# A change to a kernel

A Trainium2 kernel in Tile for eight cores. Each change is traced through the code before it is run; then its result is given, and at the end why.

## The reference

~~~python
import numpy as np
import jax
import jax.numpy as jnp
def _softmax(x, axis=-1):
    return jax.nn.softmax(x, axis=axis)
def _gelu(x):
    return jax.nn.gelu(x, approximate=True)
def _silu(x):
    return jax.nn.silu(x)
def _sigmoid(x):
    return jax.nn.sigmoid(x)
def _layernorm(x, axis=-1, eps=1e-05):
    m = jnp.mean(x, axis=axis, keepdims=True)
    v = jnp.var(x, axis=axis, keepdims=True)
    return (x - m) / jnp.sqrt(v + eps)
def _scatter_add(tgt, idx, src, axis=0):
    return tgt.at[idx].add(src)
def _segment_sum(src, seg, n):
    return jax.ops.segment_sum(src, seg, n)
kernel_name = 'mk_macaron_d1_jaxref_r4_137a34'
def setup_float32(seed: int=0):
    np.random.seed(seed)
    _w = jnp.asarray
    def _L0_attn_setup():
        import jax, jax.numpy as jnp
        import numpy as np
        B, N, C = (4, 1370, 256)
        H, DH = (16, C // 16)
        N_ROPE = 1369
        def _rotate_half(x):
            x1, x2 = jnp.split(x, 2, axis=-1)
            return jnp.concatenate([-x2, x1], axis=-1)
        def _rope_apply(x, sin, cos):
            return x * cos + _rotate_half(x) * sin
        key = jax.random.key(0)
        ks = jax.random.split(key, 7)
        return {'x': jax.random.normal(ks[0], (B, N, C), dtype=jnp.float32), 'sin': jax.random.normal(ks[1], (N_ROPE, DH), dtype=jnp.float32), 'cos': jax.random.normal(ks[2], (N_ROPE, DH), dtype=jnp.float32), 'w_qkv': jax.random.normal(ks[3], (C, 3 * C), dtype=jnp.float32) * C ** (-0.5), 'b_qkv': jax.random.normal(ks[4], (3 * C,), dtype=jnp.float32) * 0.02, 'w_proj': jax.random.normal(ks[5], (C, C), dtype=jnp.float32) * C ** (-0.5), 'b_proj': jax.random.normal(ks[6], (C,), dtype=jnp.float32) * 0.02}
    _L0_attn_in = _L0_attn_setup()
    def _L0_ffn_setup():
        import jax, jax.numpy as jnp
        import numpy as np
        B, T, D, F_FF, E, TOP_K = (8, 512, 256, 1024, 8, 2)
        CAP_FACTOR = 1.25
        key = jax.random.key(0)
        ks = jax.random.split(key, 7)
        s = 0.02
        return {'x': jax.random.normal(ks[0], (B, T, D), dtype=jnp.float32), 'w_router': jax.random.normal(ks[1], (D, E), dtype=jnp.float32) * s, 'b_router': jnp.zeros((E,), dtype=jnp.float32), 'w1': jax.random.normal(ks[2], (E, D, F_FF), dtype=jnp.float32) * s, 'b1': jnp.zeros((E, F_FF), dtype=jnp.float32), 'w2': jax.random.normal(ks[3], (E, F_FF, D), dtype=jnp.float32) * s, 'b2': jnp.zeros((E, D), dtype=jnp.float32)}
    _L0_ffn_in = _L0_ffn_setup()
    _d = {'L0_attn_x': _L0_attn_in['x'], 'L0_attn_sin': _L0_attn_in['sin'], 'L0_attn_cos': _L0_attn_in['cos'], 'L0_attn_w_qkv': _L0_attn_in['w_qkv'], 'L0_attn_b_qkv': _L0_attn_in['b_qkv'], 'L0_attn_w_proj': _L0_attn_in['w_proj'], 'L0_attn_b_proj': _L0_attn_in['b_proj'], 'L0_ffn_w_router': _L0_ffn_in['w_router'], 'L0_ffn_b_router': _L0_ffn_in['b_router'], 'L0_ffn_w1': _L0_ffn_in['w1'], 'L0_ffn_b1': _L0_ffn_in['b1'], 'L0_ffn_w2': _L0_ffn_in['w2'], 'L0_ffn_b2': _L0_ffn_in['b2']}
    _x0 = _d['L0_attn_x']
    _d['L0_attn_x'] = jax.random.normal(jax.random.fold_in(jax.random.key(0), 1), (2, 2048, 256), dtype=_x0.dtype)
    del _x0
    return _d
def reference_float32(L0_attn_x, L0_attn_sin, L0_attn_cos, L0_attn_w_qkv, L0_attn_b_qkv, L0_attn_w_proj, L0_attn_b_proj, L0_ffn_w_router, L0_ffn_b_router, L0_ffn_w1, L0_ffn_b1, L0_ffn_w2, L0_ffn_b2):
    def _L0_attn_ref(x, sin, cos, w_qkv, b_qkv, w_proj, b_proj):
        import jax, jax.numpy as jnp
        import numpy as np
        B, N, C = (4, 1370, 256)
        H, DH = (16, C // 16)
        N_ROPE = 1369
        def _rotate_half(x):
            x1, x2 = jnp.split(x, 2, axis=-1)
            return jnp.concatenate([-x2, x1], axis=-1)
        def _rope_apply(x, sin, cos):
            return x * cos + _rotate_half(x) * sin
        b, n, c = x.shape
        qkv = (x @ w_qkv + b_qkv).reshape(b, n, 3, H, DH).transpose(2, 0, 3, 1, 4)
        q, k, v = (qkv[0], qkv[1], qkv[2])
        prefix = n - sin.shape[-2]
        q = jnp.concatenate([q[:, :, :prefix, :], _rope_apply(q[:, :, prefix:, :], sin, cos)], axis=-2)
        k = jnp.concatenate([k[:, :, :prefix, :], _rope_apply(k[:, :, prefix:, :], sin, cos)], axis=-2)
        scale = 1.0 / jnp.sqrt(jnp.asarray(DH, dtype=x.dtype))
        attn = jnp.einsum('bhqd,bhkd->bhqk', q, k) * scale
        attn = jax.nn.softmax(attn, axis=-1)
        out = jnp.einsum('bhqk,bhkd->bhqd', attn, v)
        out = out.transpose(0, 2, 1, 3).reshape(b, n, c)
        return out @ w_proj + b_proj
    def _L0_ffn_ref(x, w_router, b_router, w1, b1, w2, b2):
        import jax, jax.numpy as jnp
        import numpy as np
        B, T, D, F_FF, E, TOP_K = (8, 512, 256, 1024, 8, 2)
        CAP_FACTOR = 1.25
        b, t, d = x.shape
        n = b * t
        e = w_router.shape[1]
        xf = x.reshape(n, d)
        logits = xf.astype(jnp.float32) @ w_router + b_router
        gates = jax.nn.softmax(logits, axis=-1)
        topv, topi = jax.lax.top_k(gates, TOP_K)
        cap = max(1, int(CAP_FACTOR * n / e))
        e_flat = topi.reshape(-1)
        g_flat = topv.reshape(-1)
        tok = jnp.repeat(jnp.arange(n), TOP_K)
        onehot = jax.nn.one_hot(e_flat, e, dtype=jnp.int32)
        pos = jnp.cumsum(onehot, axis=0)[jnp.arange(n * TOP_K), e_flat] - 1
        keep = pos < cap
        posc = jnp.minimum(pos, cap - 1)
        buf = jnp.zeros((e, cap, d), x.dtype).at[e_flat, posc].add(jnp.where(keep[:, None], xf[tok], 0.0))
        h = jax.nn.gelu(jnp.einsum('ecd,edf->ecf', buf, w1) + b1[:, None, :], approximate=False)
        out = jnp.einsum('ecf,efd->ecd', h, w2) + b2[:, None, :]
        og = out[e_flat, posc]
        w = jnp.where(keep, g_flat, 0.0).astype(x.dtype)
        y = jnp.zeros((n, d), x.dtype).at[tok].add(w[:, None] * og)
        ws = jnp.zeros((n,), x.dtype).at[tok].add(w)
        y = jnp.where((ws > 0.0)[:, None], y / jnp.maximum(ws, 1e-06)[:, None], y)
        return y.reshape(b, t, d)
    x = L0_attn_x
    x = x + 0.5 * _L0_ffn_ref(_layernorm(x, axis=-1), L0_ffn_w_router, L0_ffn_b_router, L0_ffn_w1, L0_ffn_b1, L0_ffn_w2, L0_ffn_b2)
    x = x + _L0_attn_ref(_layernorm(x, axis=-1), L0_attn_sin, L0_attn_cos, L0_attn_w_qkv, L0_attn_b_qkv, L0_attn_w_proj, L0_attn_b_proj)
    x = x + 0.5 * _L0_ffn_ref(_layernorm(x, axis=-1), L0_ffn_w_router, L0_ffn_b_router, L0_ffn_w1, L0_ffn_b1, L0_ffn_w2, L0_ffn_b2)
    return x
_drawn_inputs = setup_float32
def setup_float32(seed=0):
    import zlib
    import numpy as np
    out = dict(_drawn_inputs(seed))
    spreads = {'L0_ffn_b_router': (0.0, 0.1), 'L0_ffn_b1': (0.0, 0.318), 'L0_ffn_b2': (0.0, 0.1)}
    factors = {}
    for name, (base, spread) in spreads.items():
        noise = np.random.default_rng([zlib.crc32(name.encode()), seed]).standard_normal(out[name].shape)
        drawn = base * np.exp(spread * noise) if base else spread * noise
        out[name] = jnp.asarray(drawn.astype(out[name].dtype))
    for name, factor in factors.items():
        out[name] = (out[name] * factor).astype(out[name].dtype)
    return out
def setup_inputs():
    return {k: jnp.asarray(v).astype(jnp.bfloat16) for k, v in setup_float32(0).items()}
def reference(**inputs):
    out = reference_float32(**{k: v.astype(jnp.float32) for k, v in inputs.items()})
    return jax.tree.map(lambda v: v.astype(jnp.bfloat16), out)
~~~

## The kernel

This version passes the check below. Parts that the changes do not touch are left out, as marked.

~~~python
import numpy as np
import ml_dtypes
import concourse.bass as bass
from concourse import mybir
from concourse.kernels.custom_comms.mesh import tile_mesh_allgather_device, tile_mesh_alltoall_device
from contextlib import nullcontext
from concourse.libnrt import PhysicalAddress, get_dma_mask_from_physical, logical_to_physical_core_id
BF = mybir.dt.bfloat16
F32 = mybir.dt.float32
U32 = mybir.dt.uint32
ALU = mybir.AluOpType
ACTF = mybir.ActivationFunctionType
AX = mybir.AxisListType
GROUPS = [list(range(8))]
CAP = 640
def input_shard_spec():
    return {}
NS = 112
# ... lines 19 to 22 left out
def _consts():
    p = np.arange(128)
    ident = np.eye(128)
    ustrict = (p[:, None] < p[None, :]).astype(np.float32)
    ones = np.ones((128, 128))
# ... lines 28 to 31 left out
    return np.concatenate([ident, ustrict, ones, perm, bsel], axis=1).astype(ml_dtypes.bfloat16)
def kernel(tc, ins, outs):
    nc = tc.nc
    x, out = ins["L0_attn_x"][:], outs[0][:]
    V, A, P, T, SP = nc.vector, nc.scalar, nc.gpsimd, nc.tensor, nc.sync
# ... lines 37 to 39 left out
    sm_d = nc.inline_tensor(np.concatenate([np.tile(np.arange(8.0), (128, 4)), np.eye(128)[:, 0:8], (rows < 16)[:, None], ((rows == 16) | (rows == 17))[:, None]], axis=1).astype(np.float32), name="cio8")
    iota_d = nc.inline_tensor(np.repeat(np.arange(1.0, NS + 1), 8)[None, :].astype(ml_dtypes.bfloat16), name="ciota")
    pre_d = nc.inline_tensor(np.concatenate([np.ones((679, 16)), np.zeros((679, 16))], axis=1).astype(ml_dtypes.bfloat16), name="cpre")
    mk_d = nc.inline_tensor((np.arange(8)[None, :] < np.arange(8)[:, None]).astype(ml_dtypes.bfloat16), name="mkc")
    with (
        tc.sbuf_pool(name="w", bufs=1) as wp,
        tc.sbuf_pool(name="sb", bufs=1) as sb,
        tc.sbuf_pool(name="rot", bufs=2) as rp,
        tc.sbuf_pool(name="pp", bufs=4) as ppool,
        tc.psum_pool(name="big", bufs=3) as big,
        tc.psum_pool(name="acc", bufs=2) as accp,
        tc.tile_pool(name="dram", bufs=1, space=bass.MemoryType.DRAM) as dp,
        tc.manual_schedule(engines={ENG_PE, mybir.EngineType.SP}),
    ):
        def ps_big(dtype=F32):
            return big.tile([128, 1024], dtype, name="psb", tag="big")
        def ps_acc():
            return accp.tile([128, 512], F32, name="psa", tag="acc")
        xb = sb.tile([128, 4, 256], BF, name="xb")
        xv = x.rearrange("b n d -> (b n) d").rearrange("(i p c) d -> c p i d", c=8, p=128)
        SP.dma_start(out=xb[:], in_=xv[bass.ds(pid, 1)].squeeze(0))
        wrb = wp.tile([128, 2, 8], BF, name="wrb")
        A.dma_start(out=wrb[:], in_=ins["L0_ffn_w_router"][:].rearrange("(k p) e -> p k e", p=128))
        cb = wp.tile([128, 520], BF, name="cb")
        A.dma_start(out=cb[:], in_=cb_d[:, :])
        ident, ustrict, ones, perm = (cb[:, k * 128:(k + 1) * 128] for k in range(4))
        bsel = cb[:, 512:520]
        identf = wp.tile([128, 128], F32, name="identf")
        P.tensor_copy(out=identf[:], in_=ident)
        brt = wp.tile([128, 8], BF, name="brt")
        A.dma_start(out=brt[:], in_=ins["L0_ffn_b_router"][:].partition_broadcast(128))
        io8 = wp.tile([128, 42], F32, name="io8")
        A.dma_start(out=io8[:], in_=sm_d[:, :])
        iota8 = io8[:, 0:32].rearrange("p (i e) -> p i e", e=8)
        id8f, qrows, mrows = io8[0:8, 32:40], io8[:, 40:41], io8[:, 41:42]
        maskc = wp.tile([128, 8], BF, name="maskc")
        SP.dma_start(out=maskc[:], in_=mk_d[bass.ds(pid, 1), :].squeeze(0).partition_broadcast(128))
        iotaE = wp.tile([128, NS, 8], BF, name="iotaE")
        SP.dma_start(out=iotaE[:].rearrange("p s e -> p (s e)"), in_=iota_d[0, :].partition_broadcast(128))
# ... lines 79 to 82 left out
        def load_expert(e, gate=None):
            d = SP.dma_start(out=w1t[e], in_=ins["L0_ffn_w1"][e].rearrange("(k p) f -> p k f", p=128))
            if gate is not None:
                tc.add_manual_dep(d.ins, gate.ins.name, mybir.DependencyInfo(mybir.DependencyClass.Sync, mybir.DependencyReason.DATA), reason="weights behind the choice exchange")
            SP.dma_start(out=w2t[e], in_=ins["L0_ffn_w2"][e].rearrange("(c p) d -> p c d", p=128))
        b1r = wp.tile([64, 128], BF, name="b1r")
        b2t = wp.tile([128, 8, 256], BF, name="b2t")
        wqkv = wp.tile([128, 2, 768], BF, name="wqkv")
        bqkv = wp.tile([1, 768], BF, name="bqkv")
        bpt = wp.tile([1, 256], BF, name="bpt")
        wpj = wp.tile([128, 4, 256], BF, name="wpj")
        csd = dp.tile([2048, 32], BF, name="csd")
        csn = wp.tile([128, 2, 32], BF, name="csn")
        SP.dma_start(out=b1r[:], in_=ins["L0_ffn_b1"][:].rearrange("e (c f) -> (e c) f", c=8))
        load_expert(0)
        SS = sb.tile([128, 8192], BF, name="SS")
        b2r = SS[0:1, 0:2048]
        SP.dma_start(out=b2r, in_=ins["L0_ffn_b2"][:].rearrange("e d -> (e d)").unsqueeze(0))
# ... lines 101 to 115 stand in the diff
            wpv = ins["L0_attn_w_proj"][:].rearrange("(g h d) c -> h d g c", g=4, h=4)
            for h in range(4):
                SP.dma_start(out=wpj[32 * h:32 * h + 16, :, :], in_=wpv[h])
        mhalf = wp.tile([128, 4], F32, name="mhalf")
        P.memset(mhalf[:], -0.5)
        P.memset(wpj[:], 0.0)
        v1all = sb.tile([128, 2, 8, 4, 32], BF, name="v1all", tag="v1all")
        P.memset(v1all[:], 1.0)
        S, Sw = (SS[:, o_:o_ + 4096].rearrange("p (i s e) -> p i s e", i=4, e=8) for o_ in (0, 4096))
        P.memset(Sw[:, :, NS:128, :], 0.0)
        def warm(n, src):
            w = ps_big()
            for _ in range(n):
                T.matmul(w[:, 0:512], lhsT=src[:, 0:128], rhs=src[:, 0:512], start=True, stop=True)
        zt = wp.tile([128, 512], BF, name="zt")
        V.memset(zt[:], 0.0)
        warm(7, zt)
        pcs0 = ps_acc()
        for k in range(2):
            T.matmul(pcs0[:, 0:8], lhsT=ones, rhs=wrb[:, k, :], start=(k == 0), stop=(k == 1))
        wc = wp.tile([128, 2, 8], F32, name="wc")
        V.scalar_tensor_tensor(out=wc[:], in0=pcs0[:, 0:8].unsqueeze(1).to_broadcast([128, 2, 8]), scalar=-1.0 / 256, in1=wrb[:], op0=ALU.mult, op1=ALU.add)
        wch = wp.tile([128, 2, 8], BF, name="wch")
        V.tensor_copy(out=wch[:], in_=wc[:])
        wcl = wp.tile([128, 2, 8], BF, name="wcl")
        V.tensor_tensor(out=wcl[:], in0=wc[:], in1=wch[:], op=ALU.subtract)
        def stats(src, i, mv):
            st = rp.tile([128, 6], F32, name="st", tag="st")
            V.bn_stats(out=st[:], in_=src[:, i, :])
            V.bn_aggr(out=mv[:, i, :], in_=st[:])
        def rstd(mv, rs, sl):
            n = len(range(*sl.indices(4)))
            V.tensor_scalar(out=rs[:, sl], in0=mv[:, sl, 1], scalar1=1e-5, scalar2=None, op0=ALU.add)
            P.tensor_tensor(out=rs[:, sl], in0=rs[:, sl], in1=mhalf[:, 0:n], op=ALU.pow)
        class St:
            pass
        def alloc_state(nm):
# ... lines 153 to 159 stand in the diff
            parts = []
            for j, i in enumerate(tl):
                def one(k, j=j, i=i, hold={}):
                    if k == 0:
                        hold[j] = ps_acc()
                    T.transpose(out=hold[j][:, k * 128:(k + 1) * 128], in_=src[:, i, k * 128:(k + 1) * 128], identity=identf[:])
                    if k == 1:
                        cps[j](out=xt[:, j * 256:(j + 1) * 256], in_=hold[j][:, 0:256])
                parts += [lambda one=one: one(0), lambda one=one: one(1)]
            return parts
        def front_a(s, src, tl, wide, cps):
            n = len(tl)
            xt = sb.tile([128, n * 256], F32 if wide else BF, name="xt", tag=f"xt{n}")
            if wide:
                for f_ in wide_parts(src, tl, xt, cps):
                    f_()
            else:
                pt = ps_big(BF)
                for j, i in enumerate(tl):
                    for k in range(2):
                        T.transpose(out=pt[:, (j * 2 + k) * 128:(j * 2 + k + 1) * 128], in_=src[:, i, k * 128:(k + 1) * 128], identity=ident)
                for q, cp in enumerate(cps):
                    cp(out=xt[:, q * n * 128:(q + 1) * n * 128], in_=pt[:, q * n * 128:(q + 1) * n * 128])
            for i in tl:
                stats(src, i, s.mv)
            rstd(s.mv, s.rs, slice(tl[0], tl[-1] + 1, tl[1] - tl[0]))
            return xt
        def logit_parts(n, xt, ws, pl):
            seq = [(w_, k) for w_ in ws for k in range(2)]
            def one(j, q):
                w_, k = seq[q]
                T.matmul(pl[:, j * 8:(j + 1) * 8], lhsT=xt[:, (j * 2 + k) * 128:(j * 2 + k + 1) * 128], rhs=w_[:, k, :], start=(q == 0), stop=(q == len(seq) - 1))
            return [lambda j=j, q=q: one(j, q) for j in range(n) for q in range(len(seq))]
        def front_b(s, tl, xt, wide, pl=None):
            n = len(tl)
            sl = slice(tl[0], tl[-1] + 1, tl[1] - tl[0])
            if pl is None:
                pl = ps_acc()
                for f_ in logit_parts(n, xt, (wc,) if wide else (wch, wcl), pl):
                    f_()
            lg, mx, ix = s.lg, s.mx, s.ix
            sh = [128, n, 8]
            V.tensor_tensor(out=lg[:, sl, :], in0=pl[:, 0:8 * n].rearrange("p (i e) -> p i e", e=8), in1=s.rs[:, sl].unsqueeze(2).to_broadcast(sh), op=ALU.mult)
            V.tensor_tensor(out=lg[:, sl, :], in0=lg[:, sl, :], in1=brt[:].unsqueeze(1).to_broadcast(sh), op=ALU.add)
            for i in tl:
                V.max(out=mx[:, i, :], in_=lg[:, i, :])
            for i in tl:
                V.max_index(out=ix[:, i, :], in_max=mx[:, i, :], in_values=lg[:, i, :])
            V.tensor_copy(out=s.ixf[:, sl, :], in_=ix[:, sl, 0:2])
# ... lines 209 to 215 stand in the diff
            def after(ins, what):
# ... lines 217 to 238 stand in the diff
            pbs = [ps_big(), ps_big()]
# ... lines 240 to 246 stand in the diff
            for i in range(4):
                last_sw[0] = (V if i < 2 else P).tensor_tensor(out=Sw[:, i, 0:NS], in0=S[:, i, 0:NS], in1=wb[:, i:i + 1, :].to_broadcast([128, NS, 8]), op=ALU.mult)
            ST = sb.tile([128, 4, 8, 128], BF, name="ST", tag="ST")
            def st_build(i):
                pst = accp.tile([128, 1024], BF, name="psst", tag="acc")
                for e in range(8):
                    T.transpose(out=pst[:, e * 128:(e + 1) * 128], in_=Sw[:, i, :, e], identity=ident)
                if i % 2 == 0:
                    V.tensor_copy(out=ST[:NS, i], in_=pst[:NS].rearrange("p (e t) -> p e t", e=8))
                else:
                    A.copy(out=ST[:NS, i], in_=pst[:NS].rearrange("p (e t) -> p e t", e=8))
            hsb, gl = {}, {}
            def w1_stage(e):
# ... lines 260 to 266 left out
                for q in range(2):
                    V.tensor_tensor(out=hsb[e][:, 4 * q:4 * q + 4, :], in0=hv[:, 4 * q:4 * q + 4, 0:NS], in1=b1c[:, e * 8 + 4 * q:e * 8 + 4 * q + 4].unsqueeze(2).to_broadcast([128, 4, NS]), op=ALU.add)
                    last_gelu[0] = A.activation(out=gl[e][:, 4 * q:4 * q + 4, :], in_=hsb[e][:, 4 * q:4 * q + 4, :], func=ACTF.Gelu)
# ... lines 270 to 275 left out
            def w2_stage(e):
# ... lines 277 to 280 left out
                V.tensor_tensor(out=obs[e][:NS], in0=o[:NS, 0:256], in1=b2t[:NS, e, :], op=ALU.add)
            def comb(e, hf):
                for b in range(2):
                    T.matmul(y[hf][:, b * 256:(b + 1) * 256], lhsT=ST[:NS, 2 * b + hf, e, :], rhs=obs[e][:NS], start=(e == 0 and b == 0), stop=(e == 7), skip_group_check=True)
            for e in range(8):
# ... lines 286 to 290 left out
                if e in hooks:
                    hooks[e]()
                w2_stage(e)
                if e == 1:
                    y.append(ps_acc())
                if e:
                    comb(e - 1, 0)
                if e == 3:
                    slow()
            y.append(ps_acc())
# ... lines 301 to 303 left out
            fin(0, y[0])
            for e in range(2, 8):
                comb(e, 1)
            fin(1, y[1])
        def one_expert(e, xn, keyf, wb, acc, pm):
            ks = rp.tile([128, 4], BF, name="ks", tag="ks")
            V.tensor_copy(out=ks[:], in_=keyf[:, :, bass.ds(e, 1)].squeeze(2))
            kw_ = rp.tile([128, 4], BF, name="kw", tag="kw")
            V.tensor_copy(out=kw_[:], in_=wb[:, :, bass.ds(e, 1)].squeeze(2))
            w1s = SS[:, 1024:3072].rearrange("p (k f) -> p k f", k=2)
            V.tensor_copy(out=w1s, in_=w1all[:, bass.ds(e, 1)].squeeze(1))
            w2s = SS[:, 3072:5120].rearrange("p (c f) -> p c f", c=8)
            V.tensor_copy(out=w2s, in_=w2all[:, bass.ds(e, 1)].squeeze(1))
            b1s = sb.tile([128, 8], F32, name="b1s", tag="b1s")
            V.tensor_copy(out=b1s[:], in_=b1c[:].rearrange("p (e c) -> p e c", c=8)[:, bass.ds(e, 1)].squeeze(1))
            b2s = SS[:, 6912:7168]
            V.tensor_copy(out=b2s, in_=b2t[:, bass.ds(e, 1)].squeeze(1))
            Se = SS[:, 0:1024].rearrange("p (w i s) -> p w i s", w=2, i=4)
            V.memset(Se, 0.0)
            V.tensor_tensor(out=Se[:, 0, :, 0:NS], in0=iotaE[:, :, 0].unsqueeze(1).to_broadcast([128, 4, NS]), in1=ks[:].unsqueeze(2).to_broadcast([128, 4, NS]), op=ALU.is_equal)
            V.tensor_tensor(out=Se[:, 1, :, 0:NS], in0=Se[:, 0, :, 0:NS], in1=kw_[:].unsqueeze(2).to_broadcast([128, 4, NS]), op=ALU.mult)
            for k in range(2):
                for i in range(4):
                    T.matmul(pm[:, k * 512:k * 512 + 128], lhsT=xn[:, i, k * 128:(k + 1) * 128], rhs=Se[:, 0, i, :], start=(i == 0), stop=(i == 3))
            be = SS[:, 6656:6912].rearrange("p (k s) -> p k s", k=2)
            V.tensor_copy(out=be, in_=pm[:].rearrange("p (k s) -> p k s", k=2)[:, :, 0:128])
            for i in range(4):
                T.matmul(pm[:, i * 128:(i + 1) * 128], lhsT=Se[:, 1, i, :], rhs=ident, start=True, stop=True)
            STe = SS[:, 6144:6656].rearrange("p (i t) -> p i t", i=4)
            V.tensor_copy(out=STe, in_=pm[:, 0:512].rearrange("p (i t) -> p i t", i=4))
            hv = pm[:].rearrange("p (c s) -> p c s", s=128)
            for c in range(8):
                for k in range(2):
                    T.matmul(hv[:, c, :], lhsT=w1s[:, k, c * 128:(c + 1) * 128], rhs=be[:, k, :], start=(k == 0), stop=(k == 1))
            ge = SS[:, 5120:6144].rearrange("p (c s) -> p c s", c=8)
            for c in range(8):
                A.activation(out=ge[:, c, :], in_=hv[:, c, :], func=ACTF.Gelu, bias=b1s[:, c:c + 1])
            for c in range(8):
                T.matmul(pm[:, 0:256], lhsT=ge[:, c, :], rhs=w2s[:, c, :], start=(c == 0), stop=(c == 7))
            oe = rp.tile([128, 256], BF, name="oe", tag="oe")
            V.tensor_tensor(out=oe[:], in0=pm[:, 0:256], in1=b2s, op=ALU.add)
            for i in range(4):
                T.matmul(pm[:, i * 256:(i + 1) * 256], lhsT=STe[:, i, :], rhs=oe[:], start=True, stop=True)
            V.tensor_tensor(out=acc[:], in0=acc[:], in1=pm[:].rearrange("p (i d) -> p i d", i=4), op=ALU.add)
        def b2_spread():
            b2f = b2t[:].rearrange("p e d -> p (e d)")
            for q in range(2):
                pb2 = ps_big()
                for hf in range(2):
                    o_ = q * 1024 + hf * 512
                    T.matmul(pb2[:, hf * 512:(hf + 1) * 512], lhsT=ones[0:1, :], rhs=b2r[0:1, o_:o_ + 512], start=True, stop=True)
                cp = A.copy(out=b2f[:, q * 1024:(q + 1) * 1024], in_=pb2[:])
                tc.add_manual_dep(cp.ins, sa.exp.ins.name, mybir.DependencyInfo(mybir.DependencyClass.NoSync, mybir.DependencyReason.DATA), reason="behind the gate exponentials")
        def ffn(s, src, acc, fin, nm, last_tl, warm_src, after_recv=None, mid=lambda: None, early=lambda: None, warm_mid=lambda: None, wrap=nullcontext, finish=None, **kw):
# ... lines 358 to 420 stand in the diff
        T.transpose(out=pb1[:, 0:64], in_=b1r[:], identity=ident[0:64, 0:64])
        V.tensor_copy(out=b1c[:], in_=pb1[:, 0:64])
        wqk = wp.tile([128, 2, 4, 128], BF, name="wqk")
        wqr = wp.tile([128, 2, 4, 128], BF, name="wqr")
        bqk = wp.tile([1, 4, 128], BF, name="bqk")
        bqr = wp.tile([1, 4, 128], BF, name="bqr")
        csr = wp.tile([128, 2, 2, 8, 16], BF, name="csr")
        bcol = wp.tile([128, 8], F32, name="bcol")
        cst = wp.tile([128, 2, 256], BF, name="cst")
        def regroup(dst, dstr, src):
            for g in range(4):
                s = src.rearrange("p (q g h d) -> p g h q d", q=2, g=4, h=4)[:, g]
                d = dst[:, g].rearrange("p (h q d) -> p h q d", h=4, q=2)
                r = dstr[:, g].rearrange("p (h q d) -> p h q d", h=4, q=2)
                for op in (P.tensor_copy(out=d, in_=s),
                           P.tensor_copy(out=r[:, :, :, 8:16], in_=s[:, :, :, 0:8]),
# ... lines 437 to 443 stand in the diff
                regroup(wqk[:, k], wqr[:, k], wqkv[:, k, 0:512])
            regroup(bqk, bqr, bqkv[:, 0:512])
            P.tensor_copy(out=csr[:], in_=csn[:].rearrange("p u (s d) -> p u s d", s=2).unsqueeze(3).to_broadcast([128, 2, 2, 8, 16]))
        def qkv_prep_pe():
            pbias = ps_big()
            for g in range(4):
                T.matmul(pbias[:, g:g + 1], lhsT=bqk[0:1, g, :], rhs=ones[0:1, 0:1], start=True, stop=True)
                T.matmul(pbias[:, 4 + g:5 + g], lhsT=bqr[0:1, g, :], rhs=ones[0:1, 0:1], start=True, stop=True)
            for s_ in range(2):
                for u in range(2):
                    T.matmul(pbias[:, 512 + (s_ * 2 + u) * 128:512 + (s_ * 2 + u + 1) * 128], lhsT=csr[:, u, s_].rearrange("p a d -> p (a d)"), rhs=ident, start=True, stop=True)
            A.copy(out=bcol[:], in_=pbias[:, 0:8])
            A.copy(out=cst[:], in_=pbias[:, 512:1024].rearrange("p (s j) -> p s j", s=2))
        mv1 = sb.tile([128, 4, 2], F32, name="mv1")
        rs1 = sb.tile([128, 4], F32, name="rs1")
        xn1 = sb.tile([128, 4, 256], BF, name="xn1", tag="hi")
        xnT = sb.tile([128, 2, 2, 256], BF, name="xnT", tag="lo")
        snd, rcv, kz, v1 = [], [], [], []
        for u in range(2):
            snd.append(sb.tile([128, 8, 192], BF, name=f"snd{u}"))
            rcv.append(sb.tile([128, 8, 192], BF, name=f"rcv{u}"))
            kz.append(sb.tile([128, 8, 128], BF, name=f"kz{u}"))
            v1.append(v1all[:, u])
        def fin_a(u, y):
            with tc.manual_schedule(engines={mybir.EngineType.DVE}):
                sts = []
                for i in (u, u + 2):
                    V.tensor_tensor(out=x1[:, i, :], in0=x1[:, i, :], in1=y[:, (i // 2) * 256:(i // 2) * 256 + 256], op=ALU.add)
                for i in (u, u + 2):
                    sts.append(rp.tile([128, 6], F32, name="st", tag=f"st{i}"))
# ... lines 474 to 476 left out
                rstd(mv1, rs1, slice(u, 4, 2))
                for i in (u, u + 2):
                    V.tensor_scalar(out=xn1[:, i, :], in0=x1[:, i, :], scalar1=mv1[:, i, 0:1], scalar2=rs1[:, i:i + 1], op0=ALU.subtract, op1=ALU.mult)
        def fin_c(u, y):
            for i in (u, u + 2):
                V.tensor_tensor(out=oall[i][:, 0, :], in0=x2[:, i, :], in1=y[:, (i // 2) * 256:(i // 2) * 256 + 256], op=ALU.add)
        def tr_pair(u):
            ptb = ps_big(BF)
            for b in range(2):
                for k in range(2):
                    T.transpose(out=ptb[:, k * 256 + b * 128:k * 256 + (b + 1) * 128], in_=xn1[:, 2 * b + u, k * 128:(k + 1) * 128], identity=ident)
            (V.tensor_copy if u else A.copy)(out=xnT[:, u], in_=ptb[:, 0:512].rearrange("p (k t) -> p k t", k=2))
        def send_pair(u):
            tile_mesh_alltoall_device(tc, rcv[u][:], snd[u][:], replica_groups=GROUPS)
            P.tensor_copy(out=v1[u][:, :, :, 0:16], in_=rcv[u][:, :, 128:192].rearrange("p r (a d) -> p r a d", d=16))
        def v_part(u, b, hold={}):
            if b == 0:
                hold[u] = ps_acc()
            pv = hold[u]
            T.matmul(pv[:, b * 256:(b + 1) * 256], lhsT=ones[0:1, :], rhs=bqkv[0:1, 512:768], start=(b == 0), stop=False, skip_group_check=True)
            for k in range(2):
                T.matmul(pv[:, b * 256:(b + 1) * 256], lhsT=xnT[:, u, k, b * 128:(b + 1) * 128], rhs=wqkv[:, k, 512:768], start=False, stop=(k == 1), skip_group_check=True)
            if b == 1:
                (V.tensor_copy if u else A.copy)(out=snd[u][:].rearrange("p (b g) f -> p b g f", b=2)[:, :, :, 128:192], in_=pv[:].rearrange("p (b g d) -> p b g d", b=2, g=4))
        def qk_part(u, g):
            pq = ps_acc()
# ... lines 503 to 507 left out
            for q, d_ in ((0, qa), (1, qr)):
                V.scalar_tensor_tensor(out=d_[:], in0=pq[:, q * 256:(q + 1) * 256].rearrange("p (b j) -> p b j", b=2), scalar=bcol[:, 4 * q + g:4 * q + g + 1], in1=cst[:, q:q + 1, u * 128:(u + 1) * 128].to_broadcast([128, 2, 128]), op0=ALU.add, op1=ALU.mult)
# ... lines 510 to 542 left out
        tc.add_manual_dep(pl_.ins, last_gelu[0].ins.name, mybir.DependencyInfo(mybir.DependencyClass.Sync, mybir.DependencyReason.DATA), reason="table switch after the last gelu")
# ... lines 544 to 552 left out
        ro = sb.tile([128, 8, 256], BF, name="ro", tag="ro")
        x2 = sb.tile([128, 4, 256], F32, name="x2")
        sc_ = alloc_state("c")
# ... lines 556 to 593 left out
        def true_max(pes_last):
            pm, pa = ps_big(), ps_acc()
# ... lines 596 to 627 left out
            with tc.For_i(0, 8) as r:
                ks_ = rp.tile([128, 2, 128], BF, name="qs", tag="qs")
# ... lines 630 to 664 left out
        def proj_parts(u):
            parts = []
            for b in range(2):
# ... lines 668 to 671 left out
                def one(g, b=b, i=i, hold=hold):
                    T.matmul(hold["pj"][:, 0:256], lhsT=ro[:, b * 4 + g, u * 128:(u + 1) * 128], rhs=wpj[:, g, :], start=False, stop=(g == 3))
                    if g == 3:
                        V.tensor_tensor(out=x2[:, i, :], in0=x1[:, i, :], in1=hold["pj"][:, 0:256], op=ALU.add)
# ... lines 676 to 684 left out
        def sq_part(u):
            P.tensor_tensor(out=sq[:, u], in0=rcv[u][:, :, 0:128], in1=rcv[u][:, :, 0:128], op=ALU.mult)
        def early_stats():
            for i in (0, 2):
                stats(x2, i, sc_.mv)
            rstd(sc_.mv, sc_.rs, slice(0, 3, 2))
        early = {}
        def early_alloc():
            early["pl"] = ps_acc()
            early["parts"] = logit_parts(2, early["xt"], (wc,), early["pl"])
        def early_choice():
            front_b(sc_, [0, 2], early["xt"], True, early["pl"])
            side(sc_, x2, [0, 2])
        prev = None
        for (qb, kt) in steps:
# ... lines 700 to 724 left out
            if (qb, kt) == (2, 13):
                early["xt"] = sb.tile([128, 512], F32, name="xt", tag="xt2")
                early_stats()
                wpt = wide_parts(x2, [0, 2], early["xt"], (V.tensor_copy, V.tensor_copy))
                fill += [wpt[0], wpt[1], nop, nop, wpt[2], wpt[3]]
            if (qb, kt) == (3, 3):
                early_alloc()
                fill += [f for q_ in early["parts"] for f in (q_, nop)] + [early_choice]
            prev = (qb, kt, pes)
        pv_stage(*prev)
        normalise(3)
        warm(10, xta)
        for f_ in proj_parts(1):
# ... lines 738 to 743 stand in the diff
        order = (0, 2, 1, 3)
        lands = [oall[i][:, 1:8, :] for i in order]
        def send_out(cc):
            for arm in tc.SwitchCoreId([mybir.EngineType.Pool, mybir.EngineType.SP, mybir.EngineType.Activation], n=128):
                rank = arm.logical % 8
                root = phys(arm.logical - rank)
                if rank:
                    for q, i in enumerate(order):
                        cc.remote_dma(oall[i][:, rank, :], oall[i][:, 0, :], remote_sem=cc.sems[q + 4 * (rank // 4)], pid=root.pnc, routing_id=root.rid, dma_engine_mask=get_dma_mask_from_physical(arm.pa.phys, root.phys))
                else:
                    cc.wait_entry_barrier(synchronizes=lands)
                    for q in range(2):
                        (SP, A)[q].dma_start(out=ov[order[q]][:, 0:1, :], in_=oall[order[q]][:, 0:1, :])
                    for q, i in enumerate(order):
                        for hf in range(2):
                            lo, hi = max(1, 4 * hf), 4 * hf + 4
                            got = sum(get_dma_mask_from_physical(phys(arm.logical + r).phys, root.phys).bit_count() for r in range(lo, hi))
                            cc.wait_inc(cc.sems[q + 4 * hf], got, acquire=[oall[i][:, lo:hi, :]])
                            if q > 1 and hf == 0:
                                lo = 0
                            (SP, A)[hf].dma_start(out=ov[i][:, lo:hi, :], in_=oall[i][:, lo:hi, :])
        ffn(sc_, x2, x2, fin_c, "c", [1, 3], xta, finish=send_out, warm_mid=lambda: warm(5, xta),
            wrap=lambda: tc.collective(replica_groups=GROUPS, shared_outs=lands, sems=8))
~~~

## The check

Each version is built for the chip and then run in the instruction-level simulator with its race detector on. The run must end, and the outputs must be finite and agree with the reference within bounds. A version can fail by a data race, a semaphore race, a deadlock, NaN or inf, wrong values, a read of memory that it has not written, or a refusal by the build. The simulator fills memory that was never written with NaN and refuses most reads of bytes that still belong to an earlier tile. Tile gives a tile its slot at its first write; tiles of one tag take their slots in the order in which the code first writes them, while other ready work may be reordered; a deadlock over slots is found when the kernel is built. The race detector takes semaphore waits and drains, with what follows from them, as order. Queue order serves between TensorE's matmuls and transposes, except in the row-tile case below; on another engine it does not order a compute instruction's write after an earlier compute instruction's read, whatever the distance. It also counts as data races, when nothing orders them, two engines on one PSUM bank and 32-partition quadrant, reads included; two matmuls from different row tiles of one tiling mode into one bank and quadrant; and two Pool instructions in which different Q7 cores both read or both write the same 16 partitions, the cores being counted from each operand's start partition. A wait on an engine's compute instruction covers its earlier compute instructions. Most reads of SBUF or PSUM bytes last written under another tensor's name are refused, padding included.

## Change 1, to the kernel above

~~~diff
--- before.py
+++ after.py
@@ -101,15 +101,17 @@
         def qkv_loads():
             SP.dma_start(out=wqkv[:], in_=ins["L0_attn_w_qkv"][:].rearrange("(k p) f -> p k f", p=128))
             SP.dma_start(out=bqkv[:], in_=ins["L0_attn_b_qkv"][:].unsqueeze(0))
+        def rope_loads():
             SP.dma_start(out=csd[0:679, :], in_=pre_d[:, :])
             SP.dma_start(out=csd[679:2048, 0:16], in_=ins["L0_attn_cos"][:, :])
             SP.dma_start(out=csd[679:2048, 16:32], in_=ins["L0_attn_sin"][:, :])
         def late_loads(gate):
+            qkv_loads()
             for e in range(1, 8):
                 load_expert(e, gate)
                 gate = None
-                if e == 3:
-                    qkv_loads()
+                if e == 5:
+                    rope_loads()
             csv = csd[:, :].rearrange("(u p c) s -> c p u s", p=128, c=8)
             SP.dma_start(out=csn[:], in_=csv[bass.ds(pid, 1)].squeeze(0))
             SP.dma_start(out=bpt[:], in_=ins["L0_attn_b_proj"][:].unsqueeze(0))
@@ -153,7 +155,7 @@
             s = St()
             for n_, sh, dt_ in (("mv", [128, 4, 2], F32), ("rs", [128, 4], F32), ("lg", [128, 4, 8], F32), ("mx", [128, 4, 8], F32), ("ix", [128, 4, 8], U32),
                                 ("ixf", [128, 4, 2], F32), ("m0", [128, 4, 8], BF), ("m1", [128, 4, 8], BF), ("mm", [128, 4, 8], BF),
-                                ("gt", [128, 4, 8], F32), ("gs", [128, 4], F32), ("xn", [128, 4, 256], BF), ("lo", [128, 4, 256], BF), ("hi", [128, 4, 256], BF)):
+                                ("gt", [128, 4, 8], F32), ("gs", [128, 4], F32), ("nb", [128, 4], F32), ("xn", [128, 4, 256], BF), ("lo", [128, 4, 256], BF), ("hi", [128, 4, 256], BF)):
                 setattr(s, n_, sb.tile(sh, dt_, name=n_ + nm, tag=n_))
             return s
         def wide_parts(src, tl, xt, cps):
@@ -209,7 +211,12 @@
             V.tensor_tensor(out=s.m0[:, sl, :], in0=iota8[:, 0:n, :], in1=s.ixf[:, sl, 0:1].to_broadcast(sh), op=ALU.is_equal)
             V.tensor_tensor(out=s.m1[:, sl, :], in0=iota8[:, 0:n, :], in1=s.ixf[:, sl, 1:2].to_broadcast(sh), op=ALU.is_equal)
             s.last = V.tensor_tensor(out=s.mm[:, sl, :], in0=s.m0[:, sl, :], in1=s.m1[:, sl, :], op=ALU.add)
-        def side(s, src, tl, gate=None):
+        def xn_act(s, src, tl):
+            sl = slice(tl[0], tl[-1] + 1, tl[1] - tl[0])
+            V.scalar_tensor_tensor(out=s.nb[:, sl], in0=s.mv[:, sl, 0], scalar=-1.0, in1=s.rs[:, sl], op0=ALU.mult, op1=ALU.mult)
+            for i in tl:
+                A.activation(out=s.xn[:, i, :], in_=src[:, i, :], func=ACTF.Identity, scale=s.rs[:, i:i + 1], bias=s.nb[:, i:i + 1])
+        def side(s, src, tl, gate=None, act=False):
             n = len(tl)
             sl = slice(tl[0], tl[-1] + 1, tl[1] - tl[0])
             sh = [128, n, 8]
@@ -217,22 +224,24 @@
                 if what is not None:
                     tc.add_manual_dep(ins.ins, what.ins.name, mybir.DependencyInfo(mybir.DependencyClass.NoSync, mybir.DependencyReason.DATA), reason="behind the critical chain")
             after(V.tensor_tensor(out=s.gt[:, sl, :], in0=s.lg[:, sl, :], in1=s.mx[:, sl, 0:1].to_broadcast(sh), op=ALU.subtract), s.last)
-            for q, i in enumerate(tl):
-                after(V.tensor_scalar(out=s.xn[:, i, :], in0=src[:, i, :], scalar1=s.mv[:, i, 0:1], scalar2=s.rs[:, i:i + 1], op0=ALU.subtract, op1=ALU.mult), s.last if q < 2 else gate)
+            if not act:
+                for i in tl:
+                    V.tensor_scalar(out=s.xn[:, i, :], in0=src[:, i, :], scalar1=s.mv[:, i, 0:1], scalar2=s.rs[:, i:i + 1], op0=ALU.subtract, op1=ALU.mult)
             s.exp = A.activation(out=s.gt[:, sl, :], in_=s.gt[:, sl, :], func=ACTF.Exp)
             after(V.tensor_reduce(out=s.gs[:, sl], in_=s.gt[:, sl, :], axis=AX.X, op=ALU.add), gate)
             V.reciprocal(out=s.gs[:, sl], in_=s.gs[:, sl])
             V.tensor_tensor(out=s.gt[:, sl, :], in0=s.gt[:, sl, :], in1=s.gs[:, sl].unsqueeze(2).to_broadcast(sh), op=ALU.mult)
         def build_s(key):
             for i, a, b in ((0, 0, NS // 2), (0, NS // 2, NS), (1, 0, NS), (2, 0, NS), (3, 0, NS)):
-                V.tensor_tensor(out=S[:, i, a:b], in0=iotaE[:, a:b], in1=key[:, i:i + 1, :].to_broadcast([128, b - a, 8]), op=ALU.is_equal)
+                r = V.tensor_tensor(out=S[:, i, a:b], in0=iotaE[:, a:b], in1=key[:, i:i + 1, :].to_broadcast([128, b - a, 8]), op=ALU.is_equal)
+            return r
         ovf = [None]
         last_sw = [None]
         def flag_value(cnt):
             fi = sb.tile([1, 1], mybir.dt.int32, name="fi", tag="fi")
             V.tensor_reduce(out=fi[:], in_=cnt, axis=AX.X, op=ALU.max)
             ovf[0] = nc.values_load(fi[0:1, 0:1], min_val=0, max_val=512)
-        def experts(xn, wb, fin, cnt, slow, hooks={}):
+        def experts(xn, ranks, weights, fin, slow, hooks={}):
             grp = ((0, 2), (2, 4), (4, 8))
             bufT = [[sb.tile([128, b_ - a_, NS], BF, name="bufT", tag=f"bufT{k}{a_}") for a_, b_ in grp] for k in range(2)]
             hs = NS // 2
@@ -240,7 +249,14 @@
             for i, ks_, hs_ in ((0, (0, 1), (0,)), (0, (0, 1), (1,)), (1, (0, 1), (0, 1)), (2, (0,), (0, 1)), (3, (0,), (0, 1)), (2, (1,), (0, 1)), (3, (1,), (0, 1))):
                 for k, hf in ((k, hf) for k in ks_ for hf in hs_):
                     T.matmul(pbs[k][:, hf * 512:hf * 512 + hs * 8], lhsT=xn[:, i, k * 128:(k + 1) * 128], rhs=S[:, i, hf * hs:(hf + 1) * hs, :].rearrange("p s e -> p (s e)"), start=(i == 0), stop=(i == 3))
-            flag_value(cnt)
+                if (i, ks_) == (2, (0,)):
+                    kp = ranks()
+                if (i, ks_) == (2, (1,)):
+                    pcnt = ps_acc()
+                    for j in range(4):
+                        T.matmul(pcnt[:, 0:8], lhsT=ones, rhs=kp[:, j, :], start=(j == 0), stop=(j == 3))
+            flag_value(pcnt[0:1, 0:8])
+            wb = weights()
             for g, k, cp in ((0, 0, V.tensor_copy), (1, 0, V.tensor_copy), (2, 0, V.tensor_copy), (0, 1, A.copy), (1, 1, A.copy), (2, 1, A.copy)):
                 a_, b_ = grp[g]
                 cp(out=bufT[k][g][:].rearrange("p e (h s) -> p h s e", h=2), in_=pbs[k][:].rearrange("p (h x) -> p h x", h=2)[:, :, 0:hs * 8].rearrange("p h (s e) -> p h s e", e=8)[:, :, :, a_:b_])
@@ -358,63 +374,67 @@
             mm, gt, gs, xn = s.mm, s.gt, s.gs, s.xn
             mall = sb.tile([128, 8, 32], BF, name="mall", tag="mall")
             tile_mesh_allgather_device(tc, mall[:], mm[:].rearrange("p i e -> p (i e)"), "R p f -> S p R f", replica_groups=GROUPS)
-            rhs2 = sb.tile([128, 4, 16], BF, name="rhs2", tag="rhs2")
-            V.tensor_copy(out=rhs2[:, :, 8:16], in_=mm[:])
-            with nc.allow_low_precision(reason="small integer counts, exact in bf16"):
-                gate = V.tensor_reduce(out=rhs2[:, :, 0:8], in_=mall[:].rearrange("p c (i e) -> p i e c", e=8), axis=AX.X, op=ALU.add)
-            side(s, src, last_tl, gate)
+            def prefix(ps, src, last=False):
+                T.matmul(ps[:, 0:32], lhsT=ustrict, rhs=src, start=True, stop=False, skip_group_check=True)
+                for q in range(1, 4):
+                    T.matmul(ps[:, 8 * q:32], lhsT=ones, rhs=src[:, 0:32 - 8 * q], start=False, stop=last and q == 3, skip_group_check=True)
+            mmf = mm[:].rearrange("p i e -> p (i e)")
+            pl = ps_acc()
+            prefix(pl, mmf, True)
+            loc = pl[:, 0:32].rearrange("p (i e) -> p i e", e=8)
+            key = sb.tile([128, 4, 8], BF, name="key", tag="key")
+            V.scalar_tensor_tensor(out=key[:], in0=loc, scalar=1.0, in1=mm[:], op0=ALU.add, op1=ALU.mult)
+            s_done = build_s(key)
+            side(s, src, last_tl, s_done, act=True)
             gl_ = A.preload_act_table(ACTF.Gelu)
             tc.add_manual_dep(gl_.ins, s.exp.ins.name, mybir.DependencyInfo(mybir.DependencyClass.NoSync, mybir.DependencyReason.DATA), reason="table switch after the gate exponentials")
-            warm(6, warm_src)
             warm_mid()
             if after_recv:
                 after_recv(s.last)
-            mym = sb.tile([128, 8, 32], BF, name="mym", tag="mym")
-            P.tensor_tensor(out=mym[:], in0=mall[:], in1=maskc[:].unsqueeze(2).to_broadcast([128, 8, 32]), op=ALU.mult)
-            pp = ps_acc()
-            r2 = rhs2[:].rearrange("p i e -> p (i e)")
-            T.matmul(pp[:, 0:64], lhsT=ustrict, rhs=r2, start=True, stop=False, skip_group_check=True)
-            T.matmul(pp[:, 16:64], lhsT=ones, rhs=r2[:, 0:48], start=False, stop=False, skip_group_check=True)
-            T.matmul(pp[:, 32:64], lhsT=ones, rhs=r2[:, 0:32], start=False, stop=False, skip_group_check=True)
-            T.matmul(pp[:, 48:64], lhsT=ones, rhs=r2[:, 0:16], start=False, stop=False, skip_group_check=True)
-            ppv = pp[:, 0:64].rearrange("p (i e) -> p i e", e=16)
-            for c in range(8):
-                T.matmul(ppv[:, :, 0:8], lhsT=ident, rhs=mym[:, c, :].rearrange("p (i e) -> p i e", e=8), start=False, stop=(c == 7), skip_group_check=True)
             kp = sb.tile([128, 4, 8], BF, name="kp", tag="kp")
-            V.scalar_tensor_tensor(out=kp[:], in0=ppv[:, :, 0:8], scalar=CAP - 0.5, in1=mm[:], op0=ALU.is_lt, op1=ALU.mult)
-            warm(2, warm_src)
-            pcnt = ps_acc()
-            for i in range(4):
-                T.matmul(pcnt[:, 0:8], lhsT=ones, rhs=kp[:, i, :], start=(i == 0), stop=(i == 3))
-            warm(2, warm_src)
-            key = sb.tile([128, 4, 8], BF, name="key", tag="key")
-            V.scalar_tensor_tensor(out=key[:], in0=ppv[:, :, 8:16], scalar=1.0, in1=kp[:], op0=ALU.add, op1=ALU.mult)
             keyf = sb.tile([128, 4, 8], F32, name="keyf", tag="keyf")
-            build_s(key)
-            V.scalar_tensor_tensor(out=keyf[:], in0=ppv[:, :, 8:16], scalar=1.0, in1=kp[:], op0=ALU.add, op1=ALU.mult)
-            W = sb.tile([128, 4, 8], F32, name="W", tag="W")
-            V.tensor_tensor(out=W[:], in0=gt[:], in1=kp[:], op=ALU.mult)
-            V.tensor_reduce(out=gs[:], in_=W[:], axis=AX.X, op=ALU.add)
-            V.tensor_scalar(out=gs[:], in0=gs[:], scalar1=1e-6, scalar2=None, op0=ALU.max)
-            V.reciprocal(out=gs[:], in_=gs[:])
-            wb = sb.tile([128, 4, 8], BF, name="wb", tag="wb")
-            V.scalar_tensor_tensor(out=wb[:], in0=W[:], scalar=0.5, in1=gs[:].unsqueeze(2).to_broadcast([128, 4, 8]), op0=ALU.mult, op1=ALU.mult)
+            def ranks():
+                tot = sb.tile([128, 4, 8], BF, name="tot", tag="tot")
+                with nc.allow_low_precision(reason="small integer counts, exact in bf16"):
+                    red = V.tensor_reduce(out=tot[:], in_=mall[:].rearrange("p c (i e) -> p i e c", e=8), axis=AX.X, op=ALU.add)
+                tc.add_manual_dep(red.ins, s_done.ins.name, mybir.DependencyInfo(mybir.DependencyClass.NoSync, mybir.DependencyReason.DATA), reason="behind the slot selection")
+                mym = sb.tile([128, 8, 32], BF, name="mym", tag="mym")
+                P.tensor_tensor(out=mym[:], in0=mall[:], in1=maskc[:].unsqueeze(2).to_broadcast([128, 8, 32]), op=ALU.mult)
+                pp = ps_acc()
+                prefix(pp, tot[:].rearrange("p i e -> p (i e)"))
+                for c in range(8):
+                    T.matmul(pp[:, 0:32], lhsT=ident, rhs=mym[:, c, :], start=False, stop=(c == 7), skip_group_check=True)
+                V.scalar_tensor_tensor(out=kp[:], in0=pp[:, 0:32].rearrange("p (i e) -> p i e", e=8), scalar=CAP - 0.5, in1=mm[:], op0=ALU.is_lt, op1=ALU.mult)
+                V.scalar_tensor_tensor(out=keyf[:], in0=loc, scalar=1.0, in1=kp[:], op0=ALU.add, op1=ALU.mult)
+                return kp
+            def weights():
+                W = sb.tile([128, 4, 8], F32, name="W", tag="W")
+                V.tensor_tensor(out=W[:], in0=gt[:], in1=kp[:], op=ALU.mult)
+                V.tensor_reduce(out=gs[:], in_=W[:], axis=AX.X, op=ALU.add)
+                V.tensor_scalar(out=gs[:], in0=gs[:], scalar1=1e-6, scalar2=None, op0=ALU.max)
+                V.reciprocal(out=gs[:], in_=gs[:])
+                wb = sb.tile([128, 4, 8], BF, name="wb", tag="wb")
+                V.scalar_tensor_tensor(out=wb[:], in0=W[:], scalar=0.5, in1=gs[:].unsqueeze(2).to_broadcast([128, 4, 8]), op0=ALU.mult, op1=ALU.mult)
+                wbs.append(wb)
+                return wb
             def slow():
                 with tc.If(ovf[0] > NS):
                     pm = ps_big()
                     with tc.For_i(0, 4):
                         V.tensor_scalar(out=keyf[:], in0=keyf[:], scalar1=float(-NS), scalar2=None, op0=ALU.add)
                         with tc.For_i(0, 8) as e:
-                            one_expert(e, xn, keyf, wb, acc, pm)
+                            one_expert(e, xn, keyf, wbs[-1], acc, pm)
                     P.memset(Sw[:, :, NS:128, :], 0.0)
+            wbs = []
             with wrap() as cc:
-                experts(xn, wb, fin, pcnt[0:1, 0:8], slow, hooks={2: early, 7: mid}, **kw)
+                experts(xn, ranks, weights, fin, slow, hooks={2: early, 7: mid}, **kw)
                 if finish:
                     finish(cc)
         last_gelu = [None]
         sa = alloc_state("a")
         x1 = sb.tile([128, 4, 256], F32, name="x1")
         xta = front_a(sa, xb, [0, 1, 2, 3], False, (A.copy, A.copy))
+        xn_act(sa, xb, [0, 1, 2, 3])
         front_b(sa, [0, 1, 2, 3], xta, False)
         b1c = wp.tile([128, 64], F32, name="b1c")
         pb1 = ps_big(BF)
@@ -437,7 +457,7 @@
                            P.tensor_scalar(out=r[:, :, :, 0:8], in0=s[:, :, :, 8:16], scalar1=-1.0, scalar2=None, op0=ALU.mult)):
                     tc.add_manual_dep(op.ins, last_sw[0].ins.name, mybir.DependencyInfo(mybir.DependencyClass.NoSync, mybir.DependencyReason.DATA), reason="behind the combine weights")
         def qkv_prep_pool(gate):
-            late_loads(gate)
+            late_loads(None)
             A.copy(out=x1[:], in_=xb[:])
         def qkv_regroup():
             for k in range(2):
@@ -738,6 +758,7 @@
             f_()
         warm(3, xta)
         xtd = front_a(sc_, x2, [1, 3], True, (A.copy, A.copy))
+        xn_act(sc_, x2, [1, 3])
         front_b(sc_, [1, 3], xtd, True)
         oall = [sb.tile([128, 8, 256], BF, name=f"oall{i}", tag=("oall0", "oall1", "ro", "v1all")[i]) for i in range(4)]
         ov = out.rearrange("b n d -> (b n) d").rearrange("(i p c) d -> i p c d", c=8, p=128)
~~~

### Trace

1. Hunks in order.
   - Loads: `qkv_loads()` moves ahead of the expert loads; the `csd` writes become `rope_loads()`, issued after e == 5.
   - State: `nb` [128,4] F32 is added under its own tag.
   - `xn_act`: a ScalarE normalise into `s.xn`. `side` takes `act`.
   - `build_s` returns its last write to S. S is `SS[:, 0:4096]`.
   - `experts` takes `ranks` and `weights`. The rank and `pcnt` matmuls are placed among the `pbs` matmuls.
   - `ffn`: `key` comes from the local prefix `pl` (acc tag), and `build_s(key)` moves ahead of `side`, `warm_mid` and `after_recv`. `tot`, `mym`, `pp`, `kp` and `keyf` move into `ranks()`, the weights into `weights()`. Two calls of `xn_act` are added.
   - `late_loads(None)` drops the gate.

2. Loads. `csn` reads `csd` after the loop, and `rope_loads()` runs inside it at e == 5, so all three `csd` writes precede that read in program order and Tile orders them. `wqkv` and `bqkv` are only written earlier. Nothing is lost.

3. `nb` and `xn_act`. `nb = mv * -1 * rs`, then `Identity(rs*x + nb)` gives (x - mean)*rstd. The Trainium skill states that an ACTIVATE computes func(scale*in + bias) with [128,1] pointer operands, so the operands are legal. For `[1, 3]` the slice is `1:4:2`, two columns, and `front_a` writes those columns of `mv` and `rs` through `stats` and `rstd` just before. For `sc_`, rows 0 and 2 of `xn` come from `early_choice` with act False, so all four rows are written.

4. Does the local prefix give the right slots? `prefix` puts `ustrict` on columns 0:32. Then q = 1 adds ones·src[0:24] into 8:32, q = 2 adds src[0:16] into 16:32, and q = 3 adds src[0:8] into 24:32. Block 3 thus gets its own strict prefix plus blocks 2, 1 and 0. Only the first matmul starts, and it covers all 32 columns. `loc + 1` times `mm` is the local place, 0 where not chosen. The old key had `kp` as the factor; now dropped tokens also occupy slots. Their weight is zero through `W = gt * kp`, hence zero in `Sw`. Kept tokens come first in token order, so they keep the same places, and the flag counts `kp`. Values above 256 round in bf16 but never reach a match at or below 112. The selection is sound.

5. Ranks: `tot` sums the eight cores, `prefix(pp, tot)` leaves the group without a stop, and the eight identity matmuls on `mym` finish it with c == 7. Columns 0:32 match the (i e) order. `kp` has one PSUM input, and so does `keyf`.

6. Do the two acc slots jam? `pl` lives until `keyf`, `pp` until `kp`. PE order: `pl`, the pbs entries up to (2,(0,)), `pp`, the entry (3,(0,)), the entry (2,(1,)), then `pcnt`. `pcnt` takes the slot of `pl` or `pp`, freed by VectorE reads that depend only on PE work already issued. `pbs` holds two of three big slots, and no `warm` falls in between. No cycle appears in the printed lines.

7. Who else uses the bytes that the moved `build_s` writes? `b2r = SS[0:1, 0:2048]` is filled once by `SP.dma_start(out=b2r, ...)`, and `b2_spread` reads it: `T.matmul(pb2[...], lhsT=ones[0:1, :], rhs=b2r[0:1, o_:o_ + 512], ...)`. It broadcasts b2 to `b2t`, which `w2_stage` adds for every expert. S with i = 0 covers columns 0:1024 and i = 1 covers 1024:2048 of that same tile, partition 0 included. So `b2_spread` must precede the first `build_s` in program order.

8. Where is `b2_spread` called? The call is in left-out lines, but the printed ones bound it. Its body reads `sa.exp.ins`. `St` starts without an `exp`, and the only printed assignment is in `side`, called inside `ffn` for state a. A call ahead of `ffn` would find no such attribute. Hooks 2 and 7 run after expert 0's `w2_stage` has read `b2t`, and `wrap()` comes after `build_s` in both versions. In the passing version the slots after `side` and before `build_s` are `warm_mid()` and `after_recv(s.last)`, so one of those makes the call.

9. Order after the change: `s_done = build_s(key)`, then `side(...)`, then `warm_mid()` and `after_recv(s.last)`. Since `b2_spread` needs the `exp` that `side` sets, it is now traced after `build_s` wherever in that stretch it is. Tile tracks accesses in program order: the DMA of b2, the S writes over it, then the read. The read is made to wait for S. It is no race, and the bytes belong to the same tensor and are all written, so nothing is refused as unwritten.

10. What is read? On partition 0, per i, columns 0:896 are one-hot matches: a token has two chosen experts, so at most two ones per i. Columns 896:1024 are outside `a:b <= NS = 112` and still hold old b2. So `b2t` becomes about 1792 of 2048 entries of 0 or 1 with at most four ones, the rest true b2. All finite.

11. Is the error large enough? b2 has spread 0.1 in `spreads`. Two experts' biases, weighted to a sum of 0.5, are dropped in each of the two FFN passes, since `b2t` is not reloaded. That is roughly 0.035 to 0.05 per pass on outputs of order one, far more than bf16 rounding at nearly every element, plus errors up to 0.5 in a column holding a spurious one. The shifted residual also passes through layernorm and attention.

12. Remaining places. `mym` on Pool reads `mall` and `maskc`, each written before. `wbs` is filled by `weights()` before `slow` runs in `experts`. `Sw` is built after `wb`. The NoSync edge from `red` to `s_done` points backwards to an earlier instruction. None of these adds a fault.

13. Weighing: the rank and slot arithmetic holds, and the slot order is acyclic. The moved `build_s` overwrites the staged b2 row before its broadcast on every schedule, because Tile keeps that program order. The forecast is finite outputs that miss the b2 bias and disagree with the reference; the residual doubt is the unseen call site and the unseen width of the bounds.

Verdict before the run: it gives wrong values (chance of passing: 7 in 100).

### Result

The version gave wrong values.

~~~text
AssertionError: relative error 6.911525e-02 > 2e-2
assert 0.06911525256310452 < 0.02
~~~

## Trying a fix

Steps 7 to 11 found this fault: the relative error 6.911525e-02 against 2e-2 is the bias lost when `build_s` writes S over `b2r` ahead of `b2_spread`. A repair must stage b2 where nothing writes before the spread. Sw is built later, but its padding `memset` must then precede the b2 DMA.

~~~diff
--- before.py
+++ after.py
@@ -97,6 +97,5 @@
         load_expert(0)
         SS = sb.tile([128, 8192], BF, name="SS")
-        b2r = SS[0:1, 0:2048]
-        SP.dma_start(out=b2r, in_=ins["L0_ffn_b2"][:].rearrange("e d -> (e d)").unsqueeze(0))
+        b2r = SS[0:1, 4096:6144]
         def qkv_loads():
             SP.dma_start(out=wqkv[:], in_=ins["L0_attn_w_qkv"][:].rearrange("(k p) f -> p k f", p=128))
@@ -126,4 +125,5 @@
         S, Sw = (SS[:, o_:o_ + 4096].rearrange("p (i s e) -> p i s e", i=4, e=8) for o_ in (0, 4096))
         P.memset(Sw[:, :, NS:128, :], 0.0)
+        SP.dma_start(out=b2r, in_=ins["L0_ffn_b2"][:].rearrange("e d -> (e d)").unsqueeze(0))
         def warm(n, src):
             w = ps_big()
~~~

The spread now reads true b2 from the Sw half, and the `Sw` products, traced in `experts`, wait for that read. No space is added. Finite b2 values stay in padding slots 112 to 127 on partition 0; the transposes put those slots on PSUM partitions that `pst[:NS]` leaves out. The DMA waits for the Pool `memset`. The risks are a left-out use of the Sw half and a second value error hidden under the first; both look small. Chance of passing: 89 in 100.

The patched version passed the check.

The pass confirms that the overlap was the whole fault the check met; no chip ran it. The patch cures it and keeps the whole change. It gives up the zeros in the padding of `Sw` blocks 0 and 1 on partition 0, which `pst[:NS]` never copies. "must then precede the b2 DMA" is too strong: the `memset` could also follow the spread. That the spread reads the row before the `Sw` products overwrite it rests on the left-out call of `b2_spread`; the pass bears it out.

## Why change 1 failed

The deciding rule comes from the language: Tile orders accesses as the code writes them, so the read of `b2r` faithfully waits for the wrong data. Before the change `build_s` came after `warm_mid()` and `after_recv(s.last)`, so a call of `b2_spread` in either, likely there, had read the row first. The wrong order is in the built program, so a chip would compute the same wrong bias (not run).

The trace in hindsight. Steps 7 to 9 decided it: the overlap of `b2r` with S, then the bound on where `b2_spread` can be called. The recount of steps 10 and 11 agrees: 112 × 8 = 896 columns written per block of 1024, so 1792 of 2048 entries replaced.

Step 8 rests on left-out lines, since the call itself is not printed. The failing result and the pass of the patched version, which moves only the staged row and its load, bear out that the call falls after the moved `build_s` and before the `Sw` products. The patched version keeps the rank, slot and load changes that steps 2 to 6 and 12 cleared, so for the check those doubts are settled. No second fault showed.

To carry over. When a change moves a write into a shared scratch tile earlier, list every other view of those columns and check that each staged value is read before the moved write in code order; Tile will keep a wrong order as faithfully as a right one.
